# A change to a kernel

A Trainium2 kernel in raw Bass. Each change is traced through the code before it is run; then its result is given, and at the end why.

## The inputs

From the reference program:

~~~python
kernel_name = 'mk_decoder_preln_d1_seqx_r8_1fac6d'
~~~

The reference program's inputs, by name, type and shape:

~~~text
x: float32 [4, 512, 128]
ctx_1024: float32 [4, 77, 128]
L0_attn_Wq: float32 [128, 128]
L0_attn_Wk: float32 [128, 128]
L0_attn_Wv: float32 [128, 128]
L0_attn_Wo: float32 [128, 128]
L0_attn_bo: float32 [128]
L0_attn_w: float32 [16]
L0_attn_v: float32 [16]
L0_xattn_Wk: float32 [128, 128]
L0_xattn_Wv: float32 [128, 128]
L0_xattn_bv: float32 [128]
L0_xattn_Wq: float32 [128, 128]
L0_xattn_bq: float32 [128]
L0_xattn_Wo: float32 [128, 128]
L0_xattn_bo: float32 [128]
L0_ffn_ln_scale: float32 [128]
L0_ffn_ln_bias: float32 [128]
L0_ffn_attn_w: float32 [128, 128]
L0_ffn_attn_b: float32 [128]
L0_ffn_gate_w: float32 [8, 128]
L0_ffn_w1: float32 [8, 128, 512]
L0_ffn_b1: float32 [8, 512]
L0_ffn_w2: float32 [8, 512, 128]
L0_ffn_b2: float32 [8, 128]
L0_ffn_next_w: float32 [128, 128]
L0_ffn_next_b: float32 [128]
~~~

## The kernel

This version passes the check below. Parts that the changes do not touch are left out, as marked.

~~~python
from contextlib import ExitStack
import concourse.bass as bass
from concourse import mybir
ALU = mybir.AluOpType
ACT = mybir.ActivationFunctionType
AX = mybir.AxisListType
F32 = mybir.dt.float32
BF16 = mybir.dt.bfloat16
P = 128
LN_EPS = 1e-5
Q_PART = (0, 0, 1, 0, 2, 1)
K_PART = (0, 1, 0, 2, 0, 1)
SLOTS = len(Q_PART)
ROW_B1, ROW_B2, ROW_XBQ, ROW_LN_SCALE, ROW_LN_BIAS, ROW_ATTN_B, VEC_ROWS = 0, 32, 40, 41, 42, 43, 44
def decoder_kernel(nc, x, ctx_1024, L0_attn_Wq, L0_attn_Wk, L0_attn_Wv, L0_attn_Wo, L0_attn_bo, L0_attn_w,
                   L0_attn_v, L0_xattn_Wk, L0_xattn_Wv, L0_xattn_bv, L0_xattn_Wq, L0_xattn_bq, L0_xattn_Wo,
                   L0_xattn_bo, L0_ffn_ln_scale, L0_ffn_ln_bias, L0_ffn_attn_w, L0_ffn_attn_b, L0_ffn_w1,
                   L0_ffn_b1, L0_ffn_w2, L0_ffn_b2, L0_ffn_next_w, L0_ffn_next_b, out):
    B, N, D = x.shape
    H = L0_attn_w.shape[0]
    HD = D // H
    CL = ctx_1024.shape[1]
    E, _, FF = L0_ffn_w1.shape
    QT = N // P
    T = B * QT
    FC = FF // P
    HG = 4
    G = H // HG
    UNITS = G * QT
    STEPS = UNITS * HG
    VW = HD + 1
    MB = T // E
    STRIP = N + P
    PAIRS = E // QT
    BATCH_OF = [m * PAIRS + p for p in range(PAIRS) for m in range(MB)]
    ZS = 8
    SCORE_SCALE = 1.0 / float(HD) ** 0.5
    X_SCALE = 1.0 / float(D) ** 0.5
    FRONT = ("stats", "norm", "turn", "q", "k", "v", "parts")
    SIDE = ("vectors", "weights", "weights2", "context", "xkeys", "xvalues")
    STAGES = ("context", "context_turn", "attn_out", "xnorm", "xnorm_turn", "xquery", "xscore", "xprob_turn", "xcontext",
              "xout", "flat", "fnorm", "fnorm_turn", "xattn")
    SPARE = 7
    assert D == P and T % E == 0 and HG * 32 == P and PAIRS * MB == B and MB == 2
    with ExitStack() as ctx:
        def sb(name, shape, dt=F32):
            return ctx.enter_context(nc.sbuf_tensor(name, shape, dt))
        def sem(name):
            return ctx.enter_context(nc.semaphore(name))
        strip_dram = nc.dram_tensor("strip_scratch", [H, STRIP], F32, kind="Internal").ap()
        stack_dram = nc.dram_tensor("stack_scratch", [B, 2, H, SLOTS, HD, N], BF16, kind="Internal").ap()
        bank = ctx.enter_context(nc.psum_tensor("bank", [P, 8, 512], F32))
        ident = sb("ident", [P, P])
        res = sb("res", [P, T, D])
        norm = sb("norm", [P, T, D])
        flat = sb("flat", [P, T, D])
        featA = sb("featA", [P, B, N])
        featB = sb("featB", [P, B, N])
        xat = sb("xat", [P, B, N])
        stats = sb("stats", [P, QT, 6])
        mv = sb("mv", [P, T, 2])
        rstd = sb("rstd", [P, T])
        mhalf = sb("mhalf", [P, QT])
        parts = sb("parts", [P, B, 2, 3, N], BF16)
        q_stack = sb("q_stack", [P, H // 2, N], BF16)
        k_stack = sb("k_stack", [P, H // 2, N], BF16)
        gate = sb("gate", [P, H, N])
        zbuf = sb("zbuf", [P, ZS, N])
        probT = sb("probT", [P, 2 * HG, N])
        v_all = sb("v_all", [P, B, QT, H, VW])
        v_cur = sb("v_cur", [P, QT, H, VW])
        rowmax = sb("rowmax", [P, ZS])
        o_sb = sb("o_sb", [P, 2, P])
        ctx_sum = sb("ctx_sum", [P, T, H, VW])
        ctx_rec = sb("ctx_rec", [P, T, H])
        wq = sb("wq", [P, D])
        wk = sb("wk", [P, D])
        wv = sb("wv", [P, D])
        wo = sb("wo", [P, D])
        wT = sb("wT", [P, 6, D])
        XWK, XWV, XWQ, XWO, FAW, FNW = range(6)
# ... lines 82 to 84 left out
        bv_b = sb("bv_b", [P, D])
# ... lines 86 to 98 left out
        dist = xat[0:H, 0, :]
        strip = xat[0:H, 1:3, :].rearrange("h a n -> h (a n)")[:, 0:STRIP]
        xprob = featB
        xprobT = featA[0:CL, :, :]
        w2 = parts[:, :, :, :, :].rearrange("p b k r n -> p (b k r n)").bitcast(F32)[:, 0:E * FC * D].rearrange(
            "p (e c d) -> p e c d", e=E, c=FC)
        hid = gate[:, 0:4, :].rearrange("p a (c n) -> p (a c) n", c=2)
        eo = gate[:, 4:5, :].rearrange("p a (c n) -> p (a c) n", c=2)
        pre = gate[:, 5:6, :].rearrange("p a (c n) -> p (a c) n", c=2)
        act_out = gate[:, 6:7, :].rearrange("p a (c n) -> p (a c) n", c=2)
        y_out = gate[:, 7:8, :].rearrange("p a (c n) -> p (a c) n", c=2)
        ld_x = [sem(f"ld_x{b}") for b in range(B)]
        ld_hw, ld_proj, ld_vec, ld_raw, ld_bc, ld_ctx, ld_wo, ld_ffn = (
            sem(n) for n in ("ld_hw", "ld_proj", "ld_vec", "ld_raw", "ld_bc", "ld_ctx", "ld_wo", "ld_ffn"))
        pool_step, dve_step, act_step = sem("pool_step"), sem("dve_step"), sem("act_step")
        ident_ready, dist_ready, e_ready, strip_ready = (
            sem(n) for n in ("ident_ready", "dist_ready", "e_ready", "strip_ready"))
        negw_ready = sem("negw_ready")
        strip_written, gate_loaded = sem("strip_written"), sem("gate_loaded")
        ln_stats, ln_rstd, ln_done = ([sem(f"{n}{k}") for k in range(4)] for n in ("ln_stats", "ln_rstd", "ln_done"))
        xnT_psum, xnT_ready = sem("xnT_psum"), sem("xnT_ready")
        qk_psum, qk_hi, qk_res, qk_mid, qk_lo = (
            sem(n) for n in ("qk_psum", "qk_hi", "qk_res", "qk_mid", "qk_lo"))
        v_psum, v_ready = sem("v_psum"), sem("v_ready")
        side_psum, side_ready = sem("side_psum"), sem("side_ready")
        biased = sem("biased")
        stack_written = sem("stack_written")
        stack_loaded = [sem(f"stack_loaded{g}") for g in range(G)]
        v_copied, o_zero = sem("v_copied"), sem("o_zero")
        AHEAD = 5
        score_ready, rectified, gated, shifted_even, shifted_odd, turned, exped, masked, pv_done, o_copied, o_turned, ctx_saved = (
            sem(n) for n in ("score_ready", "rectified", "gated", "shifted_even", "shifted_odd", "turned", "exped", "masked", "pv_done",
                             "o_copied", "o_turned", "ctx_saved"))
        d_psum = {name: sem(f"psum_{name}") for name in STAGES}
        d_out = {name: sem(f"out_{name}") for name in STAGES}
        dve_passed, pool_passed = sem("dve_passed"), sem("pool_passed")
        xmax_ready = sem("xmax_ready")
        up_psum, hid_ready, down_psum, eo_ready, next_psum, pre_ready, act_ready, y_ready = (
            sem(n) for n in ("up_psum", "hid_ready", "down_psum", "eo_ready", "next_psum", "pre_ready",
                             "act_ready", "y_ready"))
        y_stored = [sem("y_stored0"), sem("y_stored1")]
        x_v = x.rearrange("b (q p) d -> b p q d", p=P)
        out_v = out.rearrange("b (q p) d -> q p b d", p=P)
        res_v = res[:, :, :].rearrange("p (b q) d -> p b q d", q=QT)
        def steps():
            for s in range(STEPS):
                u = s // HG
                yield s, u, u // QT, u % QT, (u // QT) * HG + s % HG
        def wait_batch(eng, signal, b, per_batch, k):
            if isinstance(b, int) and b * per_batch + k <= 0:
                return
            eng.wait_ge(signal, b * per_batch + k)
        def hold(eng, passed):
            eng.sem_inc(passed, 1)
        ACT_DELAY, DVE_DELAY, POOL_DELAY = -1, 1, 2
        def front_bank(name, b):
            return SPARE if b else {"turn": 3, "q": 4, "k": 5, "v": SPARE}[name]
        def stage_banks(b):
            return (bank[:, SPARE, :], bank[:, SPARE, :]) if b < B - 1 else (bank[:, 0, :], bank[:, 1, :])
        def spread(items, first, every):
            return [(first + int(i * every), item) for i, item in enumerate(items)]
        BESIDE = {
            0: spread([(name, b) for b in range(1, B) for name in FRONT] + [(name, None) for name in SIDE]
                      + [("bias", b) for b in range(B)], 1, 1.9),
            B - 1: spread([(name, b) for name in STAGES for b in range(B - 1)], 6, 1.35),
        }
        def beside(b, s, delay):
            if isinstance(b, int):
                for at, item in BESIDE.get(b, []):
                    if min(max(at + delay, 0), STEPS - 1) == s:
                        yield item
        def after_attention():
            tick = 0
            for i, name in enumerate(STAGES):
                yield "stage", name
                if i % 3 == 2 and tick < QT:
                    yield "tick", tick
                    tick += 1
            while tick < E + 3:
                yield "tick", tick
                tick += 1
        block = ctx.enter_context(nc.Block())
        @block.sync
        def _(sp):
            sp.dma_start(res[:, 0:QT, :], x_v[BATCH_OF[0]]).then_inc(ld_x[0], 16)
            sp.dma_start(hw[:, 0:1], L0_attn_w.rearrange("(h o) -> h o", o=1)).then_inc(ld_hw, 16)
            sp.dma_start(hw[:, 1:2], L0_attn_v.rearrange("(h o) -> h o", o=1)).then_inc(ld_hw, 16)
            for dst, src in ((wq, L0_attn_Wq), (wk, L0_attn_Wk), (wv, L0_attn_Wv)):
                sp.dma_start(dst[:, :], src).then_inc(ld_proj, 16)
            for b in range(1, B):
                sp.dma_start(res[:, b * QT:(b + 1) * QT, :], x_v[BATCH_OF[b]]).then_inc(ld_x[b], 16)
            sp.dma_start(vecs[ROW_B1:ROW_B1 + E * FC, :],
                         L0_ffn_b1.rearrange("e (c p) -> (e c) p", p=P)).then_inc(ld_vec, 16)
            sp.dma_start(vecs[ROW_B2:ROW_B2 + E, :], L0_ffn_b2).then_inc(ld_vec, 16)
            for row, src in ((ROW_XBQ, L0_xattn_bq), (ROW_LN_SCALE, L0_ffn_ln_scale),
                             (ROW_LN_BIAS, L0_ffn_ln_bias), (ROW_ATTN_B, L0_ffn_attn_b)):
                sp.dma_start(vecs[row:row + 1, :], src.rearrange("(o d) -> o d", o=1)).then_inc(ld_vec, 16)
            for i, src in enumerate((L0_xattn_Wk, L0_xattn_Wv, L0_xattn_Wq, L0_xattn_Wo, L0_ffn_attn_w,
                                     L0_ffn_next_w)):
                sp.dma_start(raw_w[:, i, :], src).then_inc(ld_raw, 16)
            for b in range(B):
                sp.dma_start(ctx_in[:, b, :], ctx_1024[BATCH_OF[b]]).then_inc(ld_ctx, 16)
            for dst, src in ((bo_b, L0_attn_bo), (bv_b, L0_xattn_bv), (xbo_b, L0_xattn_bo),
                             (nb_b, L0_ffn_next_b)):
                sp.dma_start(dst[:, :], bass.AP(tensor=src.tensor, offset=0, ap=[[0, P], [1, D]])
                             ).then_inc(ld_bc, 16)
            sp.dma_start(wo[:, :], L0_attn_Wo).then_inc(ld_wo, 16)
            sp.wait_ge(strip_ready, 1)
            sp.dma_start(strip_dram, strip).then_inc(strip_written, 16)
            sp.wait_ge(strip_written, 16)
            for g in range(G):
                sp.dma_start(gate[:, g * HG:(g + 1) * HG, :],
                             bass.AP(tensor=strip_dram.tensor, offset=g * HG * STRIP,
                                     ap=[[1, P], [STRIP, HG], [1, N]])).then_inc(gate_loaded, 16)
            def stack_batch(b, first):
                sp.wait_ge(qk_lo, b * 2 + 2)
                for qk, plan in ((0, Q_PART), (1, K_PART)):
                    for slot, part in enumerate(plan):
                        sp.dma_start(stack_dram[b, qk, :, slot, :, :], parts[:, b, qk, part, :]
                                     ).then_inc(stack_written, 16)
                sp.wait_ge(stack_written, b * (32 * SLOTS) + 32 * SLOTS)
                for g in range(G):
                    if not first:
                        sp.wait_ge(score_ready, b * STEPS - STEPS + (g + 1) * QT * HG)
                    for qk, dst in ((0, q_stack), (1, k_stack)):
                        for i in range(2):
                            h0 = g * HG + i
                            sp.dma_start(dst[64 * i:64 * i + SLOTS * HD, 2 * g:2 * g + 2, :],
                                         stack_dram[b, qk, h0:h0 + 3:2, :, :, :].rearrange("h s d t -> (s d) h t")
                                         ).then_inc(stack_loaded[g], 16)
            stack_batch(0, True)
            with sp.Fori(1, B) as b:
                stack_batch(b, False)
            sp.dma_start(w1[:, :, :], L0_ffn_w1.rearrange("e d f -> d e f")).then_inc(ld_ffn, 16)
            sp.dma_start(w2[:, :, :, :], L0_ffn_w2.rearrange("e (c p) d -> p e c d", p=P)).then_inc(ld_ffn, 16)
            for e in range(E):
                sp.wait_ge(y_ready, e + 1)
                sp.dma_start(out_v[e % QT, :, e // QT:B:PAIRS, :], y_out[:, e % 2, :].rearrange("p (m d) -> p m d", d=D)
                             ).then_inc(y_stored[e % 2], 16)
            for i in range(2):
                sp.wait_ge(y_stored[i], 16 * (E // 2))
        @block.gpsimd
        def _(pool):
            pool.memset(ident[:, :], 0.0).then_inc(pool_step, 1)
            pool.memset(mhalf[:, :], -0.5)
            pool.iota(dist, pattern=[[1, N]], base=0, channel_multiplier=0,
                      allow_small_or_imprecise_dtypes=True).then_inc(dist_ready, 1)
            pool.wait_ge(pool_step, 1)
            pool.affine_select(out=ident[:, :], in_=ident[:, :], compare_op=ALU.not_equal, fill=1.0, base=0,
                               pattern=[[-1, P]], channel_multiplier=1).then_inc(ident_ready, 1)
            steps_done = [1]
            def layer_norm_rstd(k, b):
                ts = slice(b * QT, (b + 1) * QT)
                pool.wait_ge(ln_stats[k], b + 1)
                pool.tensor_scalar(rstd[:, ts], mv[:, ts, 1], LN_EPS, 1.0, ALU.add, ALU.mult
                                   ).then_inc(pool_step, 1)
                steps_done[0] += 1
                pool.wait_ge(pool_step, steps_done[0])
                pool.tensor_tensor(rstd[:, ts], rstd[:, ts], mhalf[:, :], ALU.pow).then_inc(ln_rstd[k], 1)
            def low_part(i):
                b, qk = i // 2, i % 2
                pool.wait_ge(qk_mid, i + 1)
                pool.tensor_tensor(parts[:, b, qk, 2, :], residue[:, i % 2, :], parts[:, b, qk, 1, :],
                                   ALU.subtract).then_inc(qk_lo, 1)
            def front(name, b):
                if name == "stats":
                    layer_norm_rstd(0, b)
                elif name == "v":
                    low_part(2 * b)
                elif name == "parts":
                    low_part(2 * b + 1)
                elif name == "bias":
                    if b == 0:
                        pool.wait_ge(ld_bc, 64)
                    pool.wait_ge(ln_done[0], b + 1)
                    for t in range(b * QT, (b + 1) * QT):
                        pool.tensor_tensor(res[:, t, :], res[:, t, :], bo_b[:, :], ALU.add).then_inc(biased, 1)
            def stage(name, b):
                if name == "attn_out":
                    layer_norm_rstd(1, b)
                elif name == "xnorm_turn":
                    pool.wait_ge(ln_done[1], b + 1)
                    for t in range(b * QT, (b + 1) * QT):
                        pool.tensor_tensor(res[:, t, :], res[:, t, :], xbo_b[:, :], ALU.add).then_inc(biased, 1)
                elif name == "xout":
                    layer_norm_rstd(2, b)
                elif name == "flat":
                    layer_norm_rstd(3, b)
            for name in FRONT:
                front(name, 0)
            def mask(b, u):
                if isinstance(b, int) and b * UNITS + u < 0:
                    return
                qt = u % QT
                wait_batch(pool, exped, b, STEPS, HG * (u + 1))
                hold(pool, pool_passed)
                diag = probT[:, (u % 2) * HG:(u % 2) * HG + HG, qt * P:(qt + 1) * P]
                pool.affine_select(out=diag, in_=diag, compare_op=ALU.is_ge, fill=0.0, base=0,
                                   pattern=[[0, HG], [1, P]], channel_multiplier=-1).then_inc(masked, 1)
            def batch(b):
                for s, u, g, qt, h in steps():
                    n = (qt + 1) * P
                    if s % (QT * HG) == 0:
                        pool.wait_ge(v_ready, b + 1)
                        wait_batch(pool, pv_done, b, UNITS, (g + 1) * QT - UNITS)
                        hs = slice(g * HG, (g + 1) * HG)
                        pool.tensor_copy(v_cur[:, :, hs, :].rearrange("p k h w -> p k (h w)"),
                                         v_all[:, b, :, hs, :].rearrange("p k h w -> p k (h w)")
                                         ).then_inc(v_copied, 1)
                    if s % 2 == 1:
                        pool.wait_ge(gated, b * STEPS + s + 1)
                        hold(pool, pool_passed)
                        pool.tensor_scalar(zbuf[:, s % ZS, 0:n], zbuf[:, s % ZS, 0:n], -1.0,
                                           rowmax[:, s % ZS:s % ZS + 1], ALU.mult, ALU.add
                                           ).then_inc(shifted_odd, 1)
                    if s % HG == 1:
                        mask(b, u - 1)
                    for name, slot in beside(b, s, POOL_DELAY):
                        (front if b == 0 else stage)(name, slot)
            batch(0)
            with pool.Fori(1, B - 1) as b:
                batch(b)
            batch(B - 1)
# ... lines 322 to 326 left out
        def _(act):
            def o_copy(b, u):
                if isinstance(b, int) and b * UNITS + u < 0:
                    return
                wait_batch(act, pv_done, b, UNITS, u + 1)
                wait_batch(act, o_turned, b, UNITS, u - 1)
                nc.scalar.copy(o_sb[:, u % 2, :], bank[:, 6, 0:P]).then_inc(o_copied, 1)
            def ctx_save(b, u):
                if isinstance(b, int) and b * UNITS + u < 0:
                    return
                tile = b * QT + u % QT if u >= 0 else b * QT - QT + u % QT
                g = u % UNITS // QT
                wait_batch(act, o_turned, b, UNITS, u + 1)
                nc.scalar.copy(ctx_sum[:, tile, g * HG:(g + 1) * HG, :],
                               bank[:, 6, P:2 * P].rearrange("p (h w) -> p h w", w=32)[:, :, 0:VW]
                               ).then_inc(ctx_saved, 1)
# ... lines 343 to 348 left out
            def high(i):
                act.wait_ge(qk_psum, i + 1)
                nc.scalar.copy(parts[:, i // 2, i % 2, 0, :], bank[:, front_bank(("q", "k")[i % 2], i // 2), :]
                               ).then_inc(qk_hi, 1)
            def mid(i):
                act.wait_ge(qk_res, i + 1)
                nc.scalar.copy(parts[:, i // 2, i % 2, 1, :], residue[:, i % 2, :]).then_inc(qk_mid, 1)
            def front(name, b):
                if name == "turn":
                    act.wait_ge(xnT_psum, b + 1)
                    nc.scalar.copy(featA[:, b, :], bank[:, front_bank("turn", b), :]).then_inc(xnT_ready, 1)
                elif name == "q":
                    high(2 * b)
                elif name == "k":
                    high(2 * b + 1)
                    mid(2 * b)
                elif name == "v":
                    mid(2 * b + 1)
                elif name in SIDE[:5]:
                    n = SIDE.index(name)
                    dst, cols = ((vecT[:, :], VEC_ROWS), (wT[:, 0:4, :].rearrange("p a d -> p (a d)"), 4 * D),
                                 (wT[:, 4:6, :].rearrange("p a d -> p (a d)"), 2 * D),
                                 (ctxT[:, :, :].rearrange("p b s -> p (b s)"), B * CL),
                                 (kpT[:, :, :].rearrange("p b s -> p (b s)"), B * CL))[n]
                    act.wait_ge(side_psum, n + 1)
                    nc.scalar.copy(dst, bank[:, SPARE, 0:cols]).then_inc(side_ready, 1)
            def stage(name, b):
                low, high = stage_banks(b)
# ... lines 377 to 402 left out
            def rectify(b, s):
                n = (s // HG % QT + 1) * P
                act.wait_ge(score_ready, b * STEPS + s + 1)
                nc.scalar.activation(bank[:, s % 4, 0:n], bank[:, s % 4, 0:n], ACT.Relu).then_inc(rectified, 1)
            def batch(b, last_batch):
                for s, u, g, qt, h in steps():
                    n = (qt + 1) * P
                    if s % 2 == 0:
                        if s + AHEAD < STEPS:
                            rectify(b, s + AHEAD)
                        elif not last_batch:
                            rectify(b + 1, s + AHEAD - STEPS)
                    act.wait_ge(turned, b * STEPS + s + 1)
                    if s % HG == 0:
                        wait_batch(act, pv_done, b, UNITS, u - 1)
                    nc.scalar.activation(probT[:, (u % 2) * HG + s % HG, 0:n], bank[:, 4 + s % 2, 0:n],
                                         ACT.Exp, scale=-1.0 if s % 2 else 1.0).then_inc(exped, 1)
                    if s % HG == 2:
                        o_copy(b, u - 1)
                    if s % HG == 0:
                        ctx_save(b, u - 2)
                    for name, slot in beside(b, s, ACT_DELAY):
                        (front if b == 0 else stage)(name, slot)
            for s in range(1, AHEAD, 2):
                rectify(0, s)
            batch(0, False)
            with act.Fori(1, B - 1) as b:
                batch(b, False)
            batch(B - 1, True)
            ctx_save(B, -2)
            o_copy(B, -1)
# ... lines 434 to 455 left out
        def _(dve):
            chain = [0]
            def link(ins):
                chain[0] += 1
                ins.then_inc(dve_step, 1)
                dve.wait_ge(dve_step, chain[0])
            def layer_norm_stats(k, b):
                for q in range(QT):
                    last = dve.bn_stats(stats[:, q, :], res[:, b * QT + q, :] if k < 3 else flat[:, b * QT + q, :])
                link(last)
                for q in range(QT):
                    last = dve.bn_aggr(mv[:, b * QT + q, :], stats[:, q, :])
                last.then_inc(ln_stats[k], 1)
                dve.wait_ge(ln_stats[k], b + 1)
            def layer_norm_apply(k, b):
                src, dst = (res, norm) if k < 2 else (res, flat) if k == 2 else (flat, norm)
                dve.wait_ge(ln_rstd[k], b + 1)
                for q in range(QT):
                    t = b * QT + q
                    last = dve.tensor_scalar(dst[:, t, :], src[:, t, :], mv[:, t, 0:1], rstd[:, t:t + 1],
                                             ALU.subtract, ALU.mult)
                last.then_inc(ln_done[k], 1)
            dve.memset(strip[:, 0:P - 1], 0.0)
            dve.memset(strip[:, STRIP - 1:STRIP], 0.0)
            dve.memset(v_all[:, :, :, :, HD:VW].rearrange("p b k h w -> p (b k h w)"), 1.0)
            dve.memset(bank[:, 6, 0:P], 0.0).then_inc(o_zero, 1)
            dve.wait_ge(ld_hw, 32)
# ... lines 483 to 489 left out
            link(dve.reciprocal(dist, dist))
            dve.tensor_scalar(strip[:, P - 1:P - 1 + N], dist, hw[:, 4:5], None, ALU.mult).then_inc(strip_ready, 1)
            def front(name, b):
                if name == "stats":
                    dve.wait_ge(ld_x[b], 16)
                    layer_norm_stats(0, b)
                elif name == "norm":
                    layer_norm_apply(0, b)
                elif name in ("q", "k"):
                    i = 2 * b + (name == "k")
                    dve.wait_ge(qk_hi, i + 1)
                    if i >= 2:
                        dve.wait_ge(qk_lo, i - 1)
                    dve.tensor_tensor(residue[:, i % 2, :], bank[:, front_bank(name, b), :],
                                      parts[:, b, i % 2, 0, :], ALU.subtract).then_inc(qk_res, 1)
                elif name == "v":
                    dve.wait_ge(v_psum, b + 1)
                    dve.tensor_copy(v_all[:, b, :, :, 0:HD].rearrange("p k h w -> p (k h) w"),
                                    bank[:, front_bank(name, b), :].rearrange("p (k h w) -> p (k h) w", h=H, w=HD)
                                    ).then_inc(v_ready, 1)
                elif name == "xvalues":
                    dve.wait_ge(side_psum, 6)
                    dve.tensor_tensor(vp[:, :, :], bank[0:CL, SPARE, :].rearrange("p (b d) -> p b d", d=D),
                                      bv_b[0:CL, :].rearrange("p (o d) -> p o d", o=1).to_broadcast([CL, B, D]),
                                      ALU.add).then_inc(side_ready, 1)
            def stage(name, b):
                ts = slice(b * QT, (b + 1) * QT)
                low, high = stage_banks(b)
                if name == "context":
                    dve.wait_ge(ctx_saved, (b + 1) * UNITS)
                    link(dve.reciprocal(ctx_rec[:, ts, :], ctx_sum[:, ts, :, HD]))
                    dve.tensor_tensor(norm[:, ts, :].rearrange("p t (h w) -> p (t h) w", w=HD),
                                      ctx_sum[:, ts, :, 0:HD].rearrange("p t h w -> p (t h) w"),
                                      ctx_rec[:, ts, :].rearrange("p t (h o) -> p (t h) o", o=1
                                                                  ).to_broadcast([P, QT * H, HD]),
                                      ALU.mult).then_inc(d_out[name], 1)
                elif name == "attn_out":
                    dve.wait_ge(d_psum[name], b + 1)
# ... lines 528 to 547 left out
                    for q in range(QT):
                        t = b * QT + q
                        last = dve.scalar_tensor_tensor(out=res[:, t, :], in0=high[:, q * P:(q + 1) * P],
                                                        scalar=xrec[:, t:t + 1], in1=res[:, t, :],
                                                        op0=ALU.mult, op1=ALU.add)
                    link(last)
                    layer_norm_stats(2, b)
                elif name == "flat":
                    layer_norm_apply(2, b)
                    dve.wait_ge(ln_done[2], b + 1)
                    layer_norm_stats(3, b)
                elif name == "fnorm":
                    layer_norm_apply(3, b)
            for name in FRONT[2:]:
                front(name, 0)
            dve.wait_ge(gate_loaded, 16 * G)
            def shift(b, s):
                n = (s // HG % QT + 1) * P
                wait_batch(dve, gated, b, STEPS, s + 1)
                dve.tensor_scalar(zbuf[:, s % ZS, 0:n], zbuf[:, s % ZS, 0:n], 0.0, rowmax[:, s % ZS:s % ZS + 1],
                                  ALU.max, ALU.subtract).then_inc(shifted_even, 1)
            def batch(b):
                for s, u, g, qt, h in steps():
                    n = (qt + 1) * P
                    wait_batch(dve, turned, b, STEPS, s - ZS + 1)
                    if s % 2 == 1:
                        dve.wait_ge(rectified, b * (STEPS // 2) + s // 2 + 1)
                    else:
                        dve.wait_ge(score_ready, b * STEPS + s + 1)
                    hold(dve, dve_passed)
                    dve.tensor_tensor_reduce(zbuf[:, s % ZS, 0:n], bank[:, s % 4, 0:n],
                                             gate[:, h, 0:n][:, ::-1], 1.0, 0.0, ALU.mult, ALU.max,
                                             rowmax[:, s % ZS:s % ZS + 1]).then_inc(gated, 1)
                    if s % 2 == 1:
                        shift(b, s - 1)
                    for name, slot in beside(b, s, DVE_DELAY):
                        (front if b == 0 else stage)(name, slot)
            batch(0)
            with dve.Fori(1, B - 1) as b:
                batch(b)
            batch(B - 1)
            def tick(i):
                if 2 <= i < E + 2:
# ... lines 591 to 594 left out
                    dve.tensor_tensor(pre[:, f % 2, :].rearrange("p (m d) -> p m d", d=D),
                                      bank[:, 7, 0:MB * D].rearrange("p (m d) -> p m d", d=D),
                                      nb_b[:, :].rearrange("p (o d) -> p o d", o=1).to_broadcast([P, MB, D]),
                                      ALU.add).then_inc(pre_ready, 1)
                if i >= 3:
# ... lines 600 to 614 left out
            for what, which in after_attention():
                if what == "stage":
                    stage(which, B - 1)
                else:
                    tick(which)
        @block.tensor
        def _(pe):
            mm, turn = nc.tensor.matmul, nc.tensor.transpose
            pe.wait_ge(ident_ready, 1)
            pe.wait_ge(ld_proj, 48)
            def front(name, b):
                if name == "turn":
                    pe.wait_ge(ln_done[0], b + 1)
                    if b:
                        pe.wait_ge(v_ready, b)
                    for q in range(QT):
                        last = turn(bank[:, front_bank(name, b), q * P:(q + 1) * P], norm[:, b * QT + q, :],
                                    ident[:, :])
                    last.then_inc(xnT_psum, 1)
                elif name in ("q", "k"):
                    pe.wait_ge(xnT_ready, b + 1)
                    if b and name == "k":
                        pe.wait_ge(qk_res, 2 * b + 1)
                    mm(bank[:, front_bank(name, b), :], (wq if name == "q" else wk)[:, :], featA[:, b, :],
                       start=True, stop=True).then_inc(qk_psum, 1)
                elif name == "v":
                    if b:
                        pe.wait_ge(qk_res, 2 * b + 2)
                    for q in range(QT):
                        last = mm(bank[:, front_bank(name, b), q * P:(q + 1) * P],
                                  featA[:, b, q * P:(q + 1) * P], wv[:, :], start=True, stop=True)
                    last.then_inc(v_psum, 1)
                elif name in SIDE:
                    n = SIDE.index(name)
                    if n:
                        pe.wait_ge(side_ready, n)
                    if name == "vectors":
                        pe.wait_ge(v_ready, B)
                        pe.wait_ge(ld_vec, 96)
                        last = turn(bank[:, SPARE, 0:VEC_ROWS], vecs[:, :], ident[0:VEC_ROWS, 0:VEC_ROWS])
                    elif name == "weights":
                        pe.wait_ge(ld_raw, 96)
                        for i in range(4):
                            last = turn(bank[:, SPARE, i * P:(i + 1) * P], raw_w[:, i, :], ident[:, :])
                    elif name == "weights2":
                        for i in range(2):
                            last = turn(bank[:, SPARE, i * P:(i + 1) * P], raw_w[:, 4 + i, :], ident[:, :])
                    elif name == "context":
                        pe.wait_ge(ld_ctx, 16 * B)
                        for i in range(B):
                            last = turn(bank[:, SPARE, i * CL:(i + 1) * CL], ctx_in[:, i, :], ident[0:CL, 0:CL])
                    elif name == "xkeys":
                        last = mm(bank[:, SPARE, 0:B * CL], wT[:, XWK, :],
                                  ctxT[:, :, :].rearrange("p b s -> p (b s)"), start=True, stop=True)
                    elif name == "xvalues":
                        for i in range(B):
                            last = mm(bank[0:CL, SPARE, i * P:(i + 1) * P], ctxT[:, i, :], wT[:, XWV, :],
                                      start=True, stop=True)
                    last.then_inc(side_psum, 1)
            read_out = dict(d_out, attn_out=ln_stats[1], xout=ln_stats[2])
            bank_user = [None]
            def stage(name, b):
# ... lines 677 to 689 left out
                elif name == "attn_out":
# ... lines 691 to 693 left out
                    for cols, t in tiles:
                        last = mm(high[:, cols], featA[:, b, cols], wo[:, :], start=True, stop=True)
                elif name == "xquery":
                    pe.wait_ge(d_out["xnorm_turn"], b + 1)
                    last = mm(high, wT[:, XWQ, :], featA[:, b, :], start=True, stop=True)
                elif name == "xscore":
                    pe.wait_ge(d_out["xquery"], b + 1)
                    for cols, t in tiles:
                        last = mm(low[:, cols.start:cols.start + CL], featB[:, b, cols], kpT[:, b, :],
                                  start=True, stop=True)
                elif name == "xprob_turn":
                    pe.wait_ge(d_out["xscore"], b + 1)
                    for cols, t in tiles:
                        last = turn(high[0:CL, cols], xprob[:, b, cols.start:cols.start + CL], ident[:, :])
                elif name == "xcontext":
                    pe.wait_ge(d_out["xprob_turn"], b + 1)
                    last = mm(low, vp[:, b, :], xprobT[:, b, :], start=True, stop=True)
                elif name == "xout":
                    pe.wait_ge(d_out["xcontext"], b + 1)
                    for cols, t in tiles:
                        last = mm(high[:, cols], featA[:, b, cols], wT[:, XWO, :], start=True, stop=True)
                elif name == "xattn":
                    pe.wait_ge(d_out["fnorm_turn"], b + 1)
                    mm(high, wT[:, FAW, :], featB[:, b, :], start=True, stop=False, skip_group_check=True)
                    for cols, t in tiles:
                        last = mm(high[:, cols], flat[:, t, :], ident[:, :], start=False,
                                  stop=(t % QT == QT - 1), skip_group_check=True)
                last.then_inc(d_psum[name], 1)
            for name in FRONT:
                front(name, 0)
            pe.wait_ge(o_zero, 1)
            plan = list(steps())
            LAG = 2
            def scores(b, s):
                _, u, g, qt, h = plan[s]
                n, i, j = (qt + 1) * P, h % 2, h // 2
                if s % (QT * HG) == 0:
                    pe.wait_ge(stack_loaded[g], b * 64 + 64)
                wait_batch(pe, gated, b, STEPS, s - 3)
                r = slice(64 * i, 64 * i + SLOTS * HD)
                mm(bank[:, s % 4, 0:n], q_stack[r, j, qt * P:(qt + 1) * P], k_stack[r, j, 0:n],
                   start=True, stop=True).then_inc(score_ready, 1)
            def turn_step(b, s):
                if isinstance(b, int) and b * STEPS + s < 0:
                    return
                qt = s // HG % QT
                wait_batch(pe, shifted_odd if s % 2 else shifted_even, b, STEPS // 2, s // 2 + 1)
                wait_batch(pe, exped, b, STEPS, s - 1)
                for k in range(qt + 1):
                    last = turn(bank[:, 4 + s % 2, k * P:(k + 1) * P], zbuf[:, s % ZS, k * P:(k + 1) * P],
                                ident[:, :])
                last.then_inc(turned, 1)
            def values(b, u):
                if isinstance(b, int) and b * UNITS + u < 0:
                    return
                g, qt = u % UNITS // QT, u % QT
                wait_batch(pe, masked, b, UNITS, u + 1)
                wait_batch(pe, ctx_saved, b, UNITS, u)
                if qt == 0:
                    wait_batch(pe, v_copied, b, G, g + 1)
                for k in range(qt + 1):
                    for i in range(HG):
                        last = mm(bank[32 * i:32 * i + VW, 6, 0:P], v_cur[:, k, g * HG + i, :],
                                  probT[:, (u % 2) * HG + i, k * P:(k + 1) * P],
                                  start=(k == 0), stop=(k == qt))
                last.then_inc(pv_done, 1)
            def turn_context(b, u):
                if isinstance(b, int) and b * UNITS + u < 0:
                    return
                wait_batch(pe, o_copied, b, UNITS, u + 1)
                turn(bank[:, 6, P:2 * P], o_sb[:, u % 2, :], ident[:, :]).then_inc(o_turned, 1)
            def batch(b, last_batch):
                for s in range(STEPS):
                    if s + 3 < STEPS:
                        scores(b, s + 3)
                    elif not last_batch:
                        scores(b + 1, s + 3 - STEPS)
                    turn_step(b, s - LAG)
                    if s % HG == 0:
                        values(b, s // HG - 2)
                    if s % HG == 2:
                        turn_context(b, s // HG - 2)
                    for name, slot in beside(b, s, 0):
                        (front if b == 0 else stage)(name, slot)
            for s in range(3):
                scores(0, s)
            batch(0, False)
            with pe.Fori(1, B - 1) as b:
                batch(b, False)
            batch(B - 1, True)
            for s in range(-LAG, 0):
                turn_step(B, s)
# ... lines 786 to 789 left out
            def tick(i):
                if i < E:
# ... lines 792 to 795 left out
                    for c in range(FC):
                        if i >= 1 and c % 2 == 0:
                            pe.wait_ge(hid_ready, (i - 1) * FC + c + 2)
                        mm(bank[:, 4 + c // 2, (c % 2) * MB * P:(c % 2 + 1) * MB * P], w1[:, i, c * P:(c + 1) * P],
                           xat[:, p * MB:(p + 1) * MB, q * P:(q + 1) * P], start=True, stop=True
                           ).then_inc(up_psum, 1)
                if 2 <= i < E + 2:
# ... lines 803 to 806 left out
                    for m in range(MB):
                        last = mm(bank[:, 7, m * P:(m + 1) * P], eo[:, f % 2, m * P:(m + 1) * P],
                                  wT[:, FNW, :], start=True, stop=True)
                    last.then_inc(next_psum, 1)
                if 1 <= i < E + 1:
# ... lines 812 to 814 left out
                    for c in range(FC):
                        pe.wait_ge(hid_ready, f * FC + c + 1)
                        last = mm(bank[:, 6, 0:MB * P], w2[:, f, c, :], hid[:, (f % 2) * FC + c, :],
                                  start=(c == 0), stop=(c == FC - 1))
                    last.then_inc(down_psum, 1)
# ... lines 820 to 824 left out
_INS = ['x', 'ctx_1024', 'L0_attn_Wq', 'L0_attn_Wk', 'L0_attn_Wv', 'L0_attn_Wo', 'L0_attn_bo', 'L0_attn_w',
# ... lines 826 to 828 left out
def kernel(**inputs):
    import numpy as _np
    import concourse.bacc as _bacc
    from concourse import mybir as _mybir
    from concourse.bass_utils import run_bass_kernel_spmd as _run
    nc = _bacc.Bacc("TRN2", target_bir_lowering=False, num_devices=1)
    arrays, args = {}, []
    for name in _INS:
        a = _np.ascontiguousarray(inputs[name])
        arrays[f"in_{name}"] = a
        args.append(nc.dram_tensor(f"in_{name}", a.shape, _mybir.dt.from_np(a.dtype), kind="ExternalInput").ap())
    shape = tuple(inputs["x"].shape)
    args.append(nc.dram_tensor("out_x", shape, _mybir.dt.float32, kind="ExternalOutput").ap())
# ... lines 842 to 845 left out
~~~

## The check

Each version is built for the chip and then run in the instruction-level simulator with its race detector on. The run must end, and the outputs must be finite and agree with the reference within bounds. A version can fail by a data race, a semaphore race, a deadlock, NaN or inf, wrong values, a read of memory that it has not written, or a refusal by the build. The simulator fills memory that was never written with NaN and refuses most reads of bytes that still belong to an earlier tile.

## Change 1, to the kernel above

~~~diff
--- before.py
+++ after.py
@@ -8,8 +8,8 @@
 BF16 = mybir.dt.bfloat16
 P = 128
 LN_EPS = 1e-5
-Q_PART = (0, 0, 1, 0, 2, 1)
-K_PART = (0, 1, 0, 2, 0, 1)
+Q_PART = (0, 0, 0, 1, 1, 2)
+K_PART = (0, 1, 2, 0, 1, 0)
 SLOTS = len(Q_PART)
 ROW_B1, ROW_B2, ROW_XBQ, ROW_LN_SCALE, ROW_LN_BIAS, ROW_ATTN_B, VEC_ROWS = 0, 32, 40, 41, 42, 43, 44
 def decoder_kernel(nc, x, ctx_1024, L0_attn_Wq, L0_attn_Wk, L0_attn_Wv, L0_attn_Wo, L0_attn_bo, L0_attn_w,
@@ -48,7 +48,7 @@
         def sem(name):
             return ctx.enter_context(nc.semaphore(name))
         strip_dram = nc.dram_tensor("strip_scratch", [H, STRIP], F32, kind="Internal").ap()
-        stack_dram = nc.dram_tensor("stack_scratch", [B, 2, H, SLOTS, HD, N], BF16, kind="Internal").ap()
+        stack_dram = nc.dram_tensor("stack_scratch", [B, 2, H, HD, SLOTS, N], BF16, kind="Internal").ap()
         bank = ctx.enter_context(nc.psum_tensor("bank", [P, 8, 512], F32))
         ident = sb("ident", [P, P])
         res = sb("res", [P, T, D])
@@ -62,8 +62,7 @@
         rstd = sb("rstd", [P, T])
         mhalf = sb("mhalf", [P, QT])
         parts = sb("parts", [P, B, 2, 3, N], BF16)
-        q_stack = sb("q_stack", [P, H // 2, N], BF16)
-        k_stack = sb("k_stack", [P, H // 2, N], BF16)
+        qk_stack = sb("qk_stack", [P, 2, H // 2, N], BF16)
         gate = sb("gate", [P, H, N])
         zbuf = sb("zbuf", [P, ZS, N])
         probT = sb("probT", [P, 2 * HG, N])
@@ -114,7 +113,8 @@
         ident_ready, dist_ready, e_ready, strip_ready = (
             sem(n) for n in ("ident_ready", "dist_ready", "e_ready", "strip_ready"))
         negw_ready = sem("negw_ready")
-        strip_written, gate_loaded = sem("strip_written"), sem("gate_loaded")
+        strip_written = sem("strip_written")
+        gate_loaded = [sem(f"gate_loaded{g}") for g in range(G)]
         ln_stats, ln_rstd, ln_done = ([sem(f"{n}{k}") for k in range(4)] for n in ("ln_stats", "ln_rstd", "ln_done"))
         xnT_psum, xnT_ready = sem("xnT_psum"), sem("xnT_ready")
         qk_psum, qk_hi, qk_res, qk_mid, qk_lo = (
@@ -150,7 +150,7 @@
             eng.wait_ge(signal, b * per_batch + k)
         def hold(eng, passed):
             eng.sem_inc(passed, 1)
-        ACT_DELAY, DVE_DELAY, POOL_DELAY = -1, 1, 2
+        ACT_DELAY, DVE_DELAY, POOL_DELAY = -2, 2, 1
         def front_bank(name, b):
             return SPARE if b else {"turn": 3, "q": 4, "k": 5, "v": SPARE}[name]
         def stage_banks(b):
@@ -160,7 +160,7 @@
         BESIDE = {
             0: spread([(name, b) for b in range(1, B) for name in FRONT] + [(name, None) for name in SIDE]
                       + [("bias", b) for b in range(B)], 1, 1.9),
-            B - 1: spread([(name, b) for name in STAGES for b in range(B - 1)], 6, 1.35),
+            B - 1: spread([(name, b) for name in STAGES for b in range(B - 1)], 4, 1.38),
         }
         def beside(b, s, delay):
             if isinstance(b, int):
@@ -187,6 +187,36 @@
                 sp.dma_start(dst[:, :], src).then_inc(ld_proj, 16)
             for b in range(1, B):
                 sp.dma_start(res[:, b * QT:(b + 1) * QT, :], x_v[BATCH_OF[b]]).then_inc(ld_x[b], 16)
+            def write_stack(b):
+                sp.wait_ge(qk_lo, b * 2 + 2)
+                for slot, run in ((0, 3), (3, 2), (5, 1)):
+                    q_part, k_part = Q_PART[slot], K_PART[slot]
+                    sp.dma_start(stack_dram[b, 0, :, :, slot:slot + run, :].rearrange("h d s t -> (h d) s t"),
+                                 parts[:, b, 0, q_part:q_part + 1, :].to_broadcast([P, run, N])
+                                 ).then_inc(stack_written, 16)
+                    sp.dma_start(stack_dram[b, 1, :, :, slot:slot + run, :].rearrange("h d s t -> (h d) s t"),
+                                 parts[:, b, 1, k_part:k_part + run, :]).then_inc(stack_written, 16)
+                sp.wait_ge(stack_written, b * 96 + 96)
+            def read_stack(b, g):
+                for i in range(2):
+                    h0 = g * HG + i
+                    for qk in range(2):
+                        sp.dma_start(qk_stack[64 * i:64 * i + SLOTS * HD, qk, 2 * g:2 * g + 2, :],
+                                     stack_dram[b, qk, h0:h0 + 3:2, :, :, :].rearrange("h d s t -> (d s) h t")
+                                     ).then_inc(stack_loaded[g], 16)
+            sp.wait_ge(strip_ready, 1)
+            sp.dma_start(strip_dram, strip).then_inc(strip_written, 16)
+            sp.wait_ge(strip_written, 16)
+            def read_gate(g):
+                sp.dma_start(gate[:, g * HG:(g + 1) * HG, :],
+                             bass.AP(tensor=strip_dram.tensor, offset=g * HG * STRIP,
+                                     ap=[[1, P], [STRIP, HG], [1, N]])).then_inc(gate_loaded[g], 16)
+            read_gate(0)
+            write_stack(0)
+            for g in range(G):
+                if g:
+                    read_gate(g)
+                read_stack(0, g)
             sp.dma_start(vecs[ROW_B1:ROW_B1 + E * FC, :],
                          L0_ffn_b1.rearrange("e (c p) -> (e c) p", p=P)).then_inc(ld_vec, 16)
             sp.dma_start(vecs[ROW_B2:ROW_B2 + E, :], L0_ffn_b2).then_inc(ld_vec, 16)
@@ -203,32 +233,11 @@
                 sp.dma_start(dst[:, :], bass.AP(tensor=src.tensor, offset=0, ap=[[0, P], [1, D]])
                              ).then_inc(ld_bc, 16)
             sp.dma_start(wo[:, :], L0_attn_Wo).then_inc(ld_wo, 16)
-            sp.wait_ge(strip_ready, 1)
-            sp.dma_start(strip_dram, strip).then_inc(strip_written, 16)
-            sp.wait_ge(strip_written, 16)
-            for g in range(G):
-                sp.dma_start(gate[:, g * HG:(g + 1) * HG, :],
-                             bass.AP(tensor=strip_dram.tensor, offset=g * HG * STRIP,
-                                     ap=[[1, P], [STRIP, HG], [1, N]])).then_inc(gate_loaded, 16)
-            def stack_batch(b, first):
-                sp.wait_ge(qk_lo, b * 2 + 2)
-                for qk, plan in ((0, Q_PART), (1, K_PART)):
-                    for slot, part in enumerate(plan):
-                        sp.dma_start(stack_dram[b, qk, :, slot, :, :], parts[:, b, qk, part, :]
-                                     ).then_inc(stack_written, 16)
-                sp.wait_ge(stack_written, b * (32 * SLOTS) + 32 * SLOTS)
+            with sp.Fori(1, B) as b:
+                write_stack(b)
                 for g in range(G):
-                    if not first:
-                        sp.wait_ge(score_ready, b * STEPS - STEPS + (g + 1) * QT * HG)
-                    for qk, dst in ((0, q_stack), (1, k_stack)):
-                        for i in range(2):
-                            h0 = g * HG + i
-                            sp.dma_start(dst[64 * i:64 * i + SLOTS * HD, 2 * g:2 * g + 2, :],
-                                         stack_dram[b, qk, h0:h0 + 3:2, :, :, :].rearrange("h s d t -> (s d) h t")
-                                         ).then_inc(stack_loaded[g], 16)
-            stack_batch(0, True)
-            with sp.Fori(1, B) as b:
-                stack_batch(b, False)
+                    sp.wait_ge(score_ready, b * STEPS - STEPS + (g + 1) * QT * HG)
+                    read_stack(b, g)
             sp.dma_start(w1[:, :, :], L0_ffn_w1.rearrange("e d f -> d e f")).then_inc(ld_ffn, 16)
             sp.dma_start(w2[:, :, :, :], L0_ffn_w2.rearrange("e (c p) d -> p e c d", p=P)).then_inc(ld_ffn, 16)
             for e in range(E):
@@ -509,6 +518,7 @@
                                     ).then_inc(v_ready, 1)
                 elif name == "xvalues":
                     dve.wait_ge(side_psum, 6)
+                    dve.wait_ge(ld_bc, 64)
                     dve.tensor_tensor(vp[:, :, :], bank[0:CL, SPARE, :].rearrange("p (b d) -> p b d", d=D),
                                       bv_b[0:CL, :].rearrange("p (o d) -> p o d", o=1).to_broadcast([CL, B, D]),
                                       ALU.add).then_inc(side_ready, 1)
@@ -560,7 +570,6 @@
                     layer_norm_apply(3, b)
             for name in FRONT[2:]:
                 front(name, 0)
-            dve.wait_ge(gate_loaded, 16 * G)
             def shift(b, s):
                 n = (s // HG % QT + 1) * P
                 wait_batch(dve, gated, b, STEPS, s + 1)
@@ -569,6 +578,8 @@
             def batch(b):
                 for s, u, g, qt, h in steps():
                     n = (qt + 1) * P
+                    if isinstance(b, int) and b == 0 and s % (QT * HG) == 0:
+                        dve.wait_ge(gate_loaded[g], 16)
                     wait_batch(dve, turned, b, STEPS, s - ZS + 1)
                     if s % 2 == 1:
                         dve.wait_ge(rectified, b * (STEPS // 2) + s // 2 + 1)
@@ -731,7 +742,7 @@
                     pe.wait_ge(stack_loaded[g], b * 64 + 64)
                 wait_batch(pe, gated, b, STEPS, s - 3)
                 r = slice(64 * i, 64 * i + SLOTS * HD)
-                mm(bank[:, s % 4, 0:n], q_stack[r, j, qt * P:(qt + 1) * P], k_stack[r, j, 0:n],
+                mm(bank[:, s % 4, 0:n], qk_stack[r, 0, j, qt * P:(qt + 1) * P], qk_stack[r, 1, j, 0:n],
                    start=True, stop=True).then_inc(score_ready, 1)
             def turn_step(b, s):
                 if isinstance(b, int) and b * STEPS + s < 0:
~~~

### Trace

1. The diff in order.
 - `Q_PART`, `K_PART` reordered.
 - `stack_dram` becomes [B, 2, H, HD, SLOTS, N].
 - `q_stack`, `k_stack` merge into `qk_stack` [P, 2, H//2, N].
 - `gate_loaded` becomes a list of G semaphores.
 - Delays: ACT -1 to -2, DVE 1 to 2, POOL 2 to 1.
 - `BESIDE[B - 1]` starts at 4 with step 1.38.
 - SP gains `write_stack`, `read_stack`, `read_gate`; the strip, gate and batch-0 stack work moves ahead of the vector, weight, context, bias and `wo` loads.
 - `Fori(1, B)` on SP uses the new helpers.
 - DVE gains `ld_bc` 64 in "xvalues", loses `gate_loaded, 16 * G`, and gains a per-group wait in batch 0.
 - `scores` reads `qk_stack`.

2. Sizes. The `v` view of a 512-column bank needs QT*D = 512, so QT=4, N=512. Rows 32 to 39 hold b2, so E=8; E*FC=32 gives FC=4; MB=2 gives T=16, B=4. The stack slice `64 * i + SLOTS * HD` must fit 128 partitions and `stack_loaded` counts 64 per batch and group. The old write count `32 * SLOTS` is 192 = 12 DMAs. H=16, HD=8 fits: 48 rows, G=4, UNITS=16, STEPS=64. H=8 would need 64+96 rows and cannot be.

3. Does the slot reorder lose a product? Old pairs: (0,0),(0,1),(1,0),(0,2),(2,0),(1,1). New pairs: (0,0),(0,1),(0,2),(1,0),(1,1),(2,0). The set is the same. Runs: slot 0 run 3 has q part 0 three times and k parts 0:3; slot 3 run 2 has q part 1 twice, k parts 0:2; slot 5 has q part 2, k part 0:1. These equal the tuples.

4. Is the DRAM layout consistent? The write view "(h d) s t" merges h stride 8*6*512 with d stride 6*512 into 128 rows, matching partition h*8+d of `parts`. The q source is [128, run, 512] with step 0 on the run; the Trainium skill (DMA: Bandwidth & Descriptors) allows a source to repeat and forbids only a repeated destination. The read "h d s t -> (d s) h t" merges d stride 3072 and s stride 512 into 48 rows, h stride doubled by the step 2. Both q and k use row d*6+s, so the contraction pairs them correctly. Both SBUF sides take partitions from dim 0. No row beyond 48 is read, since `r` is `64 * i` to `64 * i + 48`.

5. Heads: g=0, i=1 loads h0=1, heads 1 and 3, to j 0 and 1; `scores` uses i=h%2, j=h//2, giving head 3 at (1,1). For g=3, i=1: heads 13 and 15 at j 6 and 7. Correct. The merged buffer has the bytes of the two old ones.

6. Counts. `write_stack` issues 6 DMAs, 96; the wait is b*96+96 (96, 192, 384 at b=3). All six are waited before any read. `read_stack` issues 4 DMAs, 64 on `stack_loaded[g]`, matching `b * 64 + 64`. Reload at b=1, g=0 waits `score_ready` 16, g=3 waits 64; at b=3, g=3 it is 192. All old readers of that group are finished, and the PE has passed its own wait, so no increment mixes.

7. Gate. `steps()` gives g=0,1,2,3 at s=0,16,32,48, the positions of the new waits. Each semaphore receives one DMA, 16. Batches 1 to 3 follow in DVE order. The strip lives in `xat`; SP waits `strip_written` 16 before the gate DMA, so DVE's `gate_loaded[0]` wait still covers the DMA read of the strip. Later `gate` reuse for `hid` comes after all four waits.

8. Can the new SP order deadlock? `strip_ready` needs `ld_hw` and `dist_ready`; the former is issued earlier. `write_stack(0)` needs `qk_lo` 2, which needs `ld_x[0]` and `ld_proj` 48, also issued earlier. The strip arithmetic in lines 483 to 489 is left out. After that the batch-0 gate and stack reads contain no wait, and the vector, raw, context, bias and `wo` loads follow before the Fori. PE "vectors", "weights", "context" waits (96, 96, 64) are reached with no circular need. `ld_bc` gets 4 DMAs, 64, so the new wait can be met.

9. Do late loads lose an order? `vecs`, `raw_w`, `ctx_in` are waited by PE; `bo_b` by the pool's `ld_bc` wait at b==0, which also covers `xbo_b`; `bv_b` by the new DVE wait, and `nb_b` is read by DVE after it. The `wo` wait is among left-out lines 691 to 693 and is not seen.

10. The delays. Semaphores carry the data order, so the question is deadlock. An item at time a runs in PE iteration a, ACT a-2, DVE a+2, Pool a+1. ACT item a may wait DVE item a, in iteration A+4 with A=a-2. `rectify` has issued to A+5 for even A and A+4 for odd A, enough. PE has issued score a+3 before its item; DVE needs a+2. DVE's `turned` need is 8 behind.

11. Pool. Iteration p=a+1 with p%4==1 masks and needs exps up to p-2 = a-1, made in ACT iteration a-1, after ACT item a. Does ACT item a need pool item a? The printed chain stats, norm, turn needs the pool item two items earlier: b=1 has 1, 2, 4; pool stats in iteration 2 waits DVE iteration 3, DVE norm in 4, PE turn in 4, ACT turn in 2. DVE iteration 4 needs score 4, from PE iteration 1. It moves. For b=2: stats 14, turn 18. Spacing one: q 20, k 21; PE 21 waits `qk_res` 5 from DVE 22, which needs score 22 (PE 19) and `qk_hi` 5 (ACT 18), `rectified` 21 (ACT 16). It moves. In b=2, v at 23: ACT 21 waits DVE 23, `rectified` 23 from ACT 18.

12. PE against Pool: PE iteration 4k needs the mask of pool iteration 4k-3, whose earlier items end by DVE iteration 4k-2, scores issued at PE 4k-5. For odd a, `turn_step(a-2)` needs pool iteration a-2. Fine.

13. Batch 3 start. "context" for b=0,1,2 is at 4,5,6, DVE 6,7,8. b=2 waits `ctx_saved` 48: ACT iteration 4 does `ctx_save(b, -1)`, waiting `o_turned` 48 from PE iteration 6, before any item there; that needs `o_copied` 48 from ACT iteration 2 and `pv_done` 48 from PE iteration 4. PE 6 needs shift(4), from DVE 5. "context_turn" b=0 is at 8: ACT 6, PE 8, satisfied by DVE 6. No cycle.

14. Ends. Batch 0: 31 items, last at 58; DVE 60. Batch 3: 42 items, last at 4+56=60; DVE 62, Pool 61. No clamp folds items together. Bank 7 reuse in batch 0 is guarded by `v_ready`, `xnT_ready`, `qk_res`, `side_ready`. The b=3 "v" read ends with `v_ready` 4 before "vectors". Stage guards through `read_out` are partly left out.

15. `w2` overlays `parts`; it is issued after `stack_written` 384, which covers the last stack writes, the DMAs that read `parts`. `w1` keeps its place.

16. Weighing: no fault found. The riskiest access is the transposed `read_stack` into `qk_stack`; the wait `b * 96 + 96` and the shared (d s) row order close it. The delay shift is the next risk, closed on printed lines by `rectify` reaching A+4. What remains is the unseen stage waits. The forecast is a pass.

Verdict before the run: it passes the check (chance of passing: 84 in 100).

### Result

The version passed the check.

## Why change 1 passed

A near version failed with a data race:

~~~text
RaceCondition: Single-core race (core 0)
READ(bv_b) without proper synchronization with prior op WRITE(bv_b) that updates ld_bc to 32, but this READ only waited on ld_bc >= 0. The prior op is SDMA packets on HWDGE queue of SP (qSPDynamicHW) engines 0,1,2,3,4,5,6,7,8,9,10,11,12,13,14,15 (#53 on engine 0).
Prior Instruction I-109 :  SP DMACopy out=[dt.float32@bv_b_set:[[128, 128], [1, 128]]] in=[dt.float32@in_L0_xattn_bv_set:[[0, 128], [1, 128]]] queue=qSPDynamicHW mode=Copy oob_is_err=True cce_op=AluOpType.bypass single_packet=False ant_dge_precooked=True  update:S[ld_bc]+=16
[cut]
~~~

From that version to this one:

~~~diff
--- before.py
+++ after.py
@@ -151,5 +151,5 @@
         def hold(eng, passed):
             eng.sem_inc(passed, 1)
-        ACT_DELAY, DVE_DELAY, POOL_DELAY = -1, 1, 2
+        ACT_DELAY, DVE_DELAY, POOL_DELAY = -2, 2, 1
         def front_bank(name, b):
             return SPARE if b else {"turn": 3, "q": 4, "k": 5, "v": SPARE}[name]
@@ -161,5 +161,5 @@
             0: spread([(name, b) for b in range(1, B) for name in FRONT] + [(name, None) for name in SIDE]
                       + [("bias", b) for b in range(B)], 1, 1.9),
-            B - 1: spread([(name, b) for name in STAGES for b in range(B - 1)], 6, 1.35),
+            B - 1: spread([(name, b) for name in STAGES for b in range(B - 1)], 4, 1.38),
         }
         def beside(b, s, delay):
@@ -519,4 +519,5 @@
                 elif name == "xvalues":
                     dve.wait_ge(side_psum, 6)
+                    dve.wait_ge(ld_bc, 64)
                     dve.tensor_tensor(vp[:, :, :], bank[0:CL, SPARE, :].rearrange("p (b d) -> p b d", d=D),
                                       bv_b[0:CL, :].rearrange("p (o d) -> p o d", o=1).to_broadcast([CL, B, D]),
~~~

The easiest place to break was the read of `bv_b` in "xvalues". In the passing kernel the four `ld_bc` loads preceded the gate loads on SP's queue, and DVE waited `dve.wait_ge(gate_loaded, 16 * G)` before its batches. By the DMA page, a semaphore increment lands only after every earlier write from that SDMA engine. The 128-partition gate and bias transfers here use all 16 engines, so the full gate count covered `bv_b` without any wait on `ld_bc`.

The change issues the gate and batch-0 stack loads before the bias loads and waits per group, so that cover is gone. Pool's `pool.wait_ge(ld_bc, 64)` does not order DVE's read of `bv_b`. It sits later: "xvalues" is at 50 (DVE 52), "bias" 0 at 52 (Pool 53).

The near version's message names this pair: READ(bv_b) against the copy that brings `ld_bc` to 32, with DVE having waited on `ld_bc >= 0`. This version adds `dve.wait_ge(ld_bc, 64)`, the full count of four DMAs, so no partial sum of concurrent loads can satisfy it. The deciding rule, that a reader needs a wait covering the load's full completion, comes from the message and the DMA page.

The trace in hindsight. Step 9 decided it: `bv_b` is closed "by the new DVE wait", and step 8 counts its 4 DMAs as 64. It did not say what `gate_loaded` had covered before.

Step 14 is false: "No clamp folds items together". With `ACT_DELAY` -2, the batch-0 items at 1 and 2 give max(-1, 0) = 0 and 0, so both fall in ACT iteration 0. They are "stats" and "norm" of batch 1, for which ACT's `front` has no branch, so nothing changes.

Steps 8, 9 and 14 name left-out lines: the strip arithmetic, the `wo` wait and the stage guards. The pass settles those doubts for the simulator only; a chip run is not run.

To carry over. When loads on one HWDGE queue are reordered, or a wait on a later load is removed or split, check for each moved load which engine reads it and whether that engine still waits on it, or on a full-count load issued behind it over the same SDMA engines.
